# A change to a kernel

A Trainium2 kernel in Tile for eight cores. Each change is traced through the code before it is run; then its result is given, and at the end why.

## The inputs

From the reference program:

~~~python
kernel_name = 'mk_seq_preln_d1_jaxref_r4_cf9b87'
~~~

The reference program's inputs, by name, type and shape, before any split over the cores:

~~~text
L0_attn_input_tensor: bfloat16 [4, 1024, 256]
L0_attn_ln_gamma: bfloat16 [256]
L0_attn_ln_beta: bfloat16 [256]
L0_attn_W_in: bfloat16 [256, 1160]
L0_attn_b_in: bfloat16 [1160]
L0_attn_A_log: bfloat16 [8]
L0_attn_D_skip: bfloat16 [8]
L0_attn_dt_bias: bfloat16 [8]
L0_attn_W_out: bfloat16 [512, 256]
L0_attn_b_out: bfloat16 [256]
L0_ffn_Wr: bfloat16 [8, 256]
L0_ffn_br: bfloat16 [8]
L0_ffn_Wl1: bfloat16 [8, 256, 1024]
L0_ffn_bl1: bfloat16 [8, 1024]
L0_ffn_Wl2: bfloat16 [8, 512, 256]
L0_ffn_bl2: bfloat16 [8, 256]
L0_ffn_biases_N: bfloat16 [8]
~~~

## The kernel

This version passes the check below. Parts that the changes do not touch are left out, as marked.

~~~python
import concourse.bass as bass
from concourse import mybir
from concourse.libnrt import PhysicalAddress
from concourse.replica_groups import get_dma_mask_from_physical, logical_to_physical_core_id
F32 = mybir.dt.float32
BF = mybir.dt.bfloat16
ACT = mybir.ActivationFunctionType
OP = mybir.AluOpType
EPS = 1e-5
CAP = 64
NT = 4
SCHED = """
xs_of 3; bt_copy; fb_copy; tri_a 2; tri_a 1; dec_copy; pdec_copy 1; xw_of 0; xw_of 1; dtx_p 1; exchange;
dtx_p 0; pdec_copy 3; hp_dec 1; ct_mm; ct_copy; st_mm 0; d_mm 2 0; l_exp 2 0; d_mm 1 1; l_exp 1 1;
d_mm 1 0; l_exp 1 0; d_mm 2 1; l_exp 2 1; d_mm 3 0; gram_mm 0; gram_mask 0; m_v 0; h_copy; hb_p 1; dtx_p 2;
st_dec_p 1; bo_swap; dtx_p 3; pdec_copy 2; base_p 0; base_p 1; xw_of 2; d_mm 3 1; l_exp 3 1; l_exp 3 0;
z_mm 0; z_act 0; in_mm 0; ti 0 0; m_v 1; ti 0 1; z_mm 1; z_act 1; in_mm 1; ti 1 0; loads; ti 1 1; y_mm 0;
yo_mm 0; y_gate 0; y_mm 1; yo_mm 1; y_gate 1; t_mm 0; yt_copy 0; gram_mm 2; gram_mask 2; m_v 2; t_mm 1;
yt_copy 1; o_mm 0; x_add 0; bn 0; aggr 0; o_mm 1; x_add 1; rs_add 0; bn 1; aggr 1; rs_add 1; rs_pow 0;
rs_pow 1; hp_dec 2; n2_of 0; z_mm 3; st_mm 1; v_mm; v_copy; n2_of 1; st_add 1; st_dec_p 2; hp_dec 3;
hb_p 2; base_p 3; z_mm 2; tr_mm 0; nt_s 0; tr_mm 1; nt_s 1; z_act 2; top_mm 0; top_max 0; top_mk 0;
top_sc 0; st_mm 2; rank_mm 0; top_mm 1; top_max 1; rank_pos 0; top_mk 1; slots 0; g_ms 0; g_th 0; y_mm 2;
rank_mm 1; rank_pos 1; slots 1; top_sc 1; g_ew 0; st_add 2; spin1; ga_mm 0 1; xg_s 0 1; ga_mm 0 0;
xg_s 0 0; in_mm 2; ti 2 1; ti 2 0; g_gw 0; hb_v 3; pw 0; base_p 2; ga_mm 1 1; xg_s 1 1; ga_mm 1 0; yo_mm 2;
xg_s 1 0; y_gate 2; in_mm 3; ti 3 1; g_ms 1; ti 3 0; m_v 3; up 0 0 0; sa 0 0 2; z_act 3; g_th 1; sa 0 0 0;
g_ew 1; g_gw 1; pw 1; pt_zero; t_mm 2; yt_copy 2; up 0 1 0; sa 0 1 2; pt_mm 0; pt_copy 0; up 0 0 1;
hT 0 0 0; hT 0 0 2; y_mm 3; up 0 1 1; hT 0 1 2; up 0 3 0; up 0 2 0; sa 0 2 0; sa 0 1 0; sa 0 2 2; sa 0 3 0;
hT 0 1 0; pt_mm 1; down 0 0; yo_mm 3; ys 0 0; pt_copy 1; o_mm 2; x_add 2; y_gate 3; bn 2; up 0 4 0;
sa 0 4 2; sa 0 3 2; sa 0 4 0; up 0 3 1; gt_mm 0; gt_copy 0; up 0 2 1; hT 0 2 2; aggr 2; up 0 4 1; hT 0 4 2;
rs_add 2; hT 0 3 0; hT 0 2 0; rs_pow 2; n2_of 2; hT 0 4 0; hT 0 3 2; down 0 1; ys 0 1; t_mm 3; yt_copy 3;
up 0 5 1; up 0 5 0; sa 0 5 2; sa 0 5 0; scat 0 0; tr_mm 2; nt_v 2; o_mm 3; x_add 3; bn 3; down 0 2; ys 0 2;
top_mm 2; top_max 2; aggr 3; top_mk 2; rs_add 3; top_sc 2; hT 0 5 0; rs_pow 3; down 0 4; ys 0 4; up 0 6 0;
sa 0 6 0; rank_mm 2; rank_pos 2; n2_of 3; g_ms 2; slots 2; hT 0 5 2; g_th 2; up 0 7 1; down 0 3; ys 0 3;
tr_mm 3; nt_s 3; sa 0 6 2; up 0 6 1; hT 0 6 0; ga_mm 2 0; xg_s 2 0; top_mm 3; top_max 3; top_mk 3;
top_sc 3; hT 0 6 2; ga_mm 2 1; scat 0 1; xg_s 2 1; up 0 7 0; sa 0 7 0; rank_mm 3; rank_pos 3; g_ms 3;
slots 3; g_ew 2; down 0 5; ys 0 5; g_th 3; down 0 6; scat 0 2; ys 0 6; sa 0 7 2; ga_mm 3 1; xg_v 3 1;
hT 0 7 0; cnt_mm; scat 0 3; cnt_copy; g_ew 3; g_gw 2; hT 0 7 2; g_gw 3; pw 2; ga_mm 3 0; scat 0 4;
scat 0 5; scat 0 6; xg_s 3 0; up 1 0 0; sa 1 0 2; sa 1 0 0; up 1 0 1; hT 1 0 2; cnt_max; hT 1 0 0;
down 0 7; ys 0 7; up 1 1 0; gt_mm 1; gt_copy 1; pt_mm 2; scat 0 7; pt_copy 2; x2 0; up 1 1 1; down 1 0;
ys 1 0; sa 1 1 0; sa 1 1 2; hT 1 1 0; hT 1 1 2; overflow; pw 3; send 0; up 1 4 0; up 1 3 0; sa 1 3 2;
up 1 2 0; sa 1 2 2; sa 1 3 0; sa 1 2 0; sa 1 4 2; up 1 2 1; hT 1 2 2; up 1 3 1; hT 1 3 0; hT 1 2 0;
hT 1 3 2; up 1 6 0; up 1 5 0; sa 1 5 0; sa 1 5 2; sa 1 6 2; sa 1 4 0; up 1 5 1; hT 1 5 0; pt_mm 3;
down 1 2; ys 1 2; pt_copy 3; up 1 7 0; sa 1 7 0; up 1 6 1; up 1 4 1; hT 1 4 2; hT 1 5 2; hT 1 4 0;
hT 1 6 2; up 1 7 1; down 1 3; ys 1 3; down 1 1; ys 1 1; sa 1 7 2; sa 1 6 0; hT 1 7 2; hT 1 6 0; hT 1 7 0;
scat 1 0; down 1 4; scat 1 1; scat 1 2; ys 1 4; down 1 5; scat 1 3; ys 1 5; down 1 6; ys 1 6; down 1 7;
scat 1 4; scat 1 5; scat 1 6; ys 1 7; scat 1 7; x2 1; send 1"""
ORDERED = {mybir.EngineType.PE, mybir.EngineType.Activation, mybir.EngineType.DVE, mybir.EngineType.Pool}
def input_shard_spec():
    return {"L0_attn_input_tensor": (("core_a", "core_b"), "hbm", None)}
def kernel(tc, ins, outs):
    nc = tc.nc
    V, S, G, PE = nc.vector, nc.scalar, nc.gpsimd, nc.tensor
    out = outs[0]
    x = ins["L0_attn_input_tensor"]
    W_in, W_out = ins["L0_attn_W_in"], ins["L0_attn_W_out"]
    Wl1, Wl2 = ins["L0_ffn_Wl1"], ins["L0_ffn_Wl2"]
    with (
        tc.sbuf_pool(name="const", bufs=1) as cp,
        tc.sbuf_pool(name="work", bufs=2) as wp,
        tc.psum_pool(name="ps", bufs=1) as pp,
    ):
        def ps_t():
            return pp.tile([128, 1024], BF, tag="pt", name="pt", bufs=2)
        def ps_m(shape=(128, 512)):
            return pp.tile(list(shape), F32, tag="mm", name="mm", bufs=6)
        x_sb = cp.tile([128, NT, 256], BF, name="x_sb")
# ... lines 67 to 69 left out
        w_in = cp.tile([128, 2, 1160], BF, name="w_in")
        w_inv = W_in[:, :].rearrange("(k p) n -> p k n", p=128)
        nc.scalar.dma_start(out=w_in[:, :, 512:1160], in_=w_inv[:, :, 512:1160])
        vec = cp.tile([4, 128], BF, name="vec")
        nc.sync.dma_start(out=vec[0:2, :], in_=ins["L0_attn_ln_gamma"][:].rearrange("(k p) -> k p", p=128))
        nc.sync.dma_start(out=vec[2:4, :], in_=ins["L0_attn_ln_beta"][:].rearrange("(k p) -> k p", p=128))
        srow = cp.tile([1, 32], BF, name="srow")
        nc.sync.dma_start(out=srow[:, 0:8], in_=ins["L0_attn_A_log"][:].unsqueeze(0))
        nc.sync.dma_start(out=srow[:, 8:16], in_=ins["L0_attn_D_skip"][:].unsqueeze(0))
        hp = cp.tile([128, 256], BF, name="hp")
        V.memset(hp[:], 0.0)
        PT = cp.tile([128, 2, 2, 8, 128], BF, name="PT")
        PTv = PT[:].rearrange("p h i (q r) t -> p (h i q) r t", r=2)
        G.memset(PTv[64:128, :, 0, :], 0.0)
        ones = cp.tile([128, 512], BF, name="ones")
        V.memset(ones[:], 1.0)
        o128 = ones[:, 0:128]
        mhalf = cp.tile([128, 4], F32, name="mhalf")
        V.memset(mhalf[:], -0.5)
        one1 = cp.tile([128, 1], F32, name="one1")
        V.memset(one1[:], 0.0)
        brow = cp.tile([128, 1160], BF, name="brow")
        V.memset(brow[:], 0.0)
        nc.sync.dma_start(out=brow[0:1, :], in_=ins["L0_attn_b_in"][:].unsqueeze(0))
        nc.sync.dma_start(out=brow[1:2, 1152:1160], in_=ins["L0_attn_dt_bias"][:].unsqueeze(0))
        w_cc = cp.tile([128, 2, 128], BF, name="w_cc")
        b_cc = cp.tile([128, 128], BF, name="b_cc")
        V.memset(b_cc[:], 0.0)
        for g in range(2):
            nc.sync.dma_start(out=w_cc[:, :, g * 64 : (g + 1) * 64], in_=w_inv[:, :, 1088:1152])
            nc.sync.dma_start(out=b_cc[0:1, g * 64 : (g + 1) * 64], in_=ins["L0_attn_b_in"][1088:1152].unsqueeze(0))
        nc.sync.dma_start(out=w_in[:, :, 0:512], in_=w_inv[:, :, 0:512])
        w_out = cp.tile([128, 4, 256], BF, name="w_out")
        nc.sync.dma_start(out=w_out[:], in_=W_out[:, :].rearrange("(k p) n -> p k n", p=128))
        bl2 = cp.tile([8, 256], BF, name="bl2")
        nc.sync.dma_start(out=bl2[:], in_=ins["L0_ffn_bl2"][:, :])
        bl2s = cp.tile([8, 256], BF, name="bl2s")
        def swapped(t):
            return [t[e ^ 1 : (e ^ 1) + 1, :] for e in range(8)]
        for e, row in enumerate(swapped(ins["L0_ffn_bl2"])):
            nc.sync.dma_start(out=bl2s[e : e + 1, :], in_=row)
        wl1 = cp.tile([128, 8, 2, 1024], BF, name="wl1")
        wl2 = cp.tile([128, 8, 4, 256], BF, name="wl2")
        def load_experts(q, part):
            if part & 1:
                nc.sync.dma_start(
                    out=wl1[:, 2 * q : 2 * q + 2, :, :],
                    in_=Wl1[2 * q : 2 * q + 2, :, :].rearrange("e (k p) n -> p e k n", p=128),
                )
            if part & 2:
                nc.sync.dma_start(
                    out=wl2[:, 2 * q : 2 * q + 2, :, :],
                    in_=Wl2[2 * q : 2 * q + 2, :, :].rearrange("e (k p) n -> p e k n", p=128),
                )
        vec2 = cp.tile([64, 128], BF, name="vec2")
        wr = cp.tile([16, 256], BF, name="wr")
        bo = cp.tile([128, 288], BF, name="bo")
        V.memset(bo[:], 0.0)
        nc.sync.dma_start(out=bo[0:1, 0:256], in_=ins["L0_attn_b_out"][:].unsqueeze(0))
        nc.sync.dma_start(out=bo[0:1, 256:264], in_=ins["L0_ffn_br"][:].unsqueeze(0))
        nc.sync.dma_start(out=bo[0:1, 264:272], in_=ins["L0_ffn_br"][:].unsqueeze(0))
        nc.sync.dma_start(out=bo[1:2, 264:272], in_=ins["L0_ffn_biases_N"][:].unsqueeze(0))
        nc.sync.dma_start(out=wr[0:8, :], in_=ins["L0_ffn_Wr"][:, :])
        for e, row in enumerate(swapped(ins["L0_ffn_Wr"])):
# ... lines 134 to 136 left out
        ident = cp.tile([128, 128], BF, name="ident")
        triU = cp.tile([128, 128], BF, name="triU")
        triS = cp.tile([128, 128], BF, name="triS")
        m1 = cp.tile([128, 128], BF, name="m1")
        triX = cp.tile([128, 128, 8], BF, name="triX")
        iotaX = cp.tile([128, 8, 64], BF, name="iotaX")
        st = cp.tile([128, NT, 6], F32, name="st")
        mv = cp.tile([128, NT, 2], F32, name="mv")
        rv = cp.tile([128, NT], F32, name="rv")
        u = cp.tile([128, NT, 256], BF, name="u")
        nT = cp.tile([128, 2, 512], BF, name="nT")
        vcol = cp.tile([128, 4], F32, name="vcol")
        bc = cp.tile([128, 16], F32, name="bc")
        eA = cp.tile([128, 8], F32, name="eA")
        D_bc = cp.tile([128, 8], BF, name="D_bc")
        dmy = cp.tile([128, 1], F32, name="dmy")
        dt = cp.tile([128, NT, 8], F32, name="dt")
        a = cp.tile([128, NT, 8], BF, name="a")
        ecs = cp.tile([128, 152], F32, name="ecs")
        dtw = cp.tile([128, 2, NT, 8], F32, name="dtw")
        xwF = cp.tile([128, NT, 8, 64], BF, name="xwF")
        DI = cp.tile([128, 8, 128], BF, name="DI")
        xs = cp.tile([128, NT, 8, 64], BF, name="xs")
        xw = cp.tile([128, 3, 8, 64], BF, name="xw")
        dtx = cp.tile([128, NT, 8, 64], BF, name="dtx")
        Bt = cp.tile([128, NT, 64], BF, name="Bt")
        BT = cp.tile([64, 512], BF, name="BT")
        CT = cp.tile([128, 512], BF, name="CT")
        dec = cp.tile([128, NT, 4], F32, name="dec")
        pdec = cp.tile([128, NT, 4], F32, name="pdec")
        H = cp.tile([128, 3, 256], F32, name="H")
        hb = cp.tile([128, NT, 256], BF, name="hb")
        Fb = cp.tile([128, 256], BF, name="Fb")
        aU = cp.tile([128, NT, 128, 8], BF, name="aU")
        M = cp.tile([128, NT, 8, 128], BF, name="M")
        sz = cp.tile([128, NT, 512], BF, name="sz")
        r1 = cp.tile([128, NT], F32, name="r1")
        nm1 = cp.tile([128, NT], F32, name="nm1")
        base = cp.tile([128, NT, 256], F32, name="base")
        vcol2 = cp.tile([128, 64], F32, name="vcol2")
        wrT = cp.tile([128, 2, 2, 16], BF, name="wrT")
        x1 = cp.tile([128, NT, 256], F32, name="x1")
        n2 = cp.tile([128, NT, 256], BF, name="n2")
        ga = [[cp.tile([128, 4, 512], BF, name=f"ga{hf}{j}") for j in range(2)] for hf in range(2)]
        def x2_of(c):
            return ga[c // 2][0][:, 0, c % 2 * 256 : c % 2 * 256 + 256]
        s2 = cp.tile([128, NT, 6], F32, name="s2")
        m2 = cp.tile([128, NT, 2], F32, name="m2")
        def spin(n, w=512):
            pw = ps_m()
            for _ in range(n):
                PE.matmul(pw[:, 0:w], lhsT=o128, rhs=ones[:, 0:w], start=True, stop=True)
        def spin_in(t, n):
            for _ in range(n):
                PE.matmul(t[:, 0:512], lhsT=o128, rhs=ones[:], start=True, stop=True)
        def tok(k, c):
            return nT[:, k, c * 128 : (c + 1) * 128]
        def proj(dst, c, lo, hi):
            PE.matmul(dst, lhsT=tok(0, c), rhs=w_in[:, 0, lo:hi], start=True, stop=False)
            PE.matmul(dst, lhsT=tok(1, c), rhs=w_in[:, 1, lo:hi], start=False, stop=False)
            PE.matmul(dst, lhsT=o128, rhs=brow[:, lo:hi], start=False, stop=True)
        def rows(t):
            return t.rearrange("p h d -> p (h d)")
        def route(logical, target):
            src, dst = logical_to_physical_core_id(logical), logical_to_physical_core_id(target)
            return PhysicalAddress.from_phys(dst), get_dma_mask_from_physical(src, dst)
# ... lines 203 to 206 left out
        ):
# ... lines 208 to 214 left out
            for c in range(NT):
                V.bn_stats(out=st[:, c, :], in_=x_sb[:, c, :])
                if c % 2:
# ... lines 218 to 220 left out
                    V.tensor_scalar(out=rv[:, hs], in0=mv[:, hs, 1], scalar1=1.0 + EPS, scalar2=EPS * EPS,
                                    op0=OP.mult, op1=OP.add)
                    G.tensor_tensor(out=rv[:, hs], in0=rv[:, hs], in1=mhalf[:, 0:2], op=OP.pow)
            spin(6)
# ... lines 225 to 229 left out
            V.tensor_copy(out=bc[:], in_=pb[:, 0:16])
            V.tensor_copy(out=D_bc[:], in_=pb[:, 8:16])
            V.tensor_scalar(out=r1[:], in0=mv[:, :, 1], scalar1=EPS, scalar2=None, op0=OP.add)
            S.activation(out=eA[:], in_=bc[:, 0:8], func=ACT.Exp)
            S.activation(out=dmy[:], in_=eA[:, 0:1], func=ACT.Softplus)
            G.tensor_copy(out=triX[:], in_=triU[:].unsqueeze(2).to_broadcast([128, 128, 8]))
            G.tensor_tensor(out=DI[:], in0=ident[:].unsqueeze(1).to_broadcast([128, 8, 128]),
                            in1=D_bc[:].unsqueeze(2).to_broadcast([128, 8, 128]), op=OP.mult)
            G.affine_select(out=triS[:], in_=o128, compare_op=OP.is_gt, fill=0.0, base=0,
# ... lines 239 to 259 left out
            def x_proj(c):
                px[c] = ps_m()
                proj(px[c][:], c, 512, 1024)
# ... lines 263 to 287 left out
            def ec(b, c):
                return ecs[:, 32 * b + 8 * c : 32 * b + 8 * c + 8]
            def a_tri(q, c):
                q.tensor_tensor(out=aU[:, c], in0=triX[:], in1=a[:, c, :].unsqueeze(1).to_broadcast([128, 128, 8]),
                                op=OP.mult)
# ... lines 293 to 296 left out
            def d_mats(c):
                Ls[c] = wp.tile([128, 8, 128], BF, name="L", bufs=4)
                for g in range(2):
                    pD = ps_m()
                    PE.matmul(pD[:], lhsT=m1[:], rhs=aU[:, c, 64 * g : 64 * g + 64, :].rearrange("p t h -> p (t h)"),
                              start=True, stop=True)
                    S.activation(out=Ls[c][:, :, 64 * g : 64 * g + 64], in_=pD[:].rearrange("p (t h) -> p h t", h=8),
                                 func=ACT.Exp)
# ... lines 305 to 310 left out
            def xw_final(c):
                V.tensor_tensor(out=xwF[:, c], in0=px[c][:].rearrange("p (h d) -> p h d", h=8),
                                in1=dtw[:, 0, c, :].unsqueeze(2).to_broadcast([128, 8, 64]), op=OP.mult)
            def xs_copy(c):
                S.copy(out=rows(xs[:, c]), in_=px[c][:])
            def xw_chunk(c):
                G.tensor_tensor(out=xw[:, c], in0=xs[:, c],
                                in1=dtw[:, 1, c, :].unsqueeze(2).to_broadcast([128, 8, 64]), op=OP.mult)
            def dtx_of(c):
                G.tensor_tensor(out=dtx[:, c], in0=xs[:, c],
                                in1=dt[:, c, :].unsqueeze(2).to_broadcast([128, 8, 64]), op=OP.mult)
# ... lines 322 to 330 left out
            def final_state(c):
                for g in range(2):
                    PE.matmul(pF[64 * g : 64 * g + 64, 0:256], lhsT=Bt[:, c, :],
                              rhs=rows(xwF[:, c, 4 * g : 4 * g + 4, :]), start=(c == 0), stop=(c == 3))
# ... lines 335 to 342 left out
            rs = cp.tile([128, NT], F32, name="rs")
            n2T = cp.tile([128, NT, 2, 128], BF, name="n2T")
            mx = cp.tile([128, NT, 8], F32, name="mx")
            mk = cp.tile([128, NT, 8], BF, name="mk")
            sc = cp.tile([128, NT, 8], F32, name="sc")
            pos = cp.tile([128, NT, 8], BF, name="pos")
            ms = cp.tile([128, NT, 8], F32, name="ms")
            sS = cp.tile([128, NT], F32, name="sS")
            th = cp.tile([128, NT, 8], F32, name="th")
            gw = cp.tile([128, NT, 8], BF, name="gw")
            P = cp.tile([128, NT, 8, 64], BF, name="P")
            gT = cp.tile([8, 2, 2, 128], BF, name="gT")
            cnt = cp.tile([1, 32], F32, name="cnt")
            top = cp.tile([1, 8], F32, name="top")
            over = cp.tile([1, 1], mybir.dt.int32, name="over")
            ps_of, sb_of = {}, {}
            def pm(key):
                ps_of[key] = ps_m()
                return ps_of[key]
            def p_t(key):
                ps_of[key] = ps_t()
                return ps_of[key]
            def sb(key, shape, bufs, dt_=BF):
                sb_of[key] = wp.tile(shape, dt_, name=key[0], bufs=bufs)
                return sb_of[key]
            def h4(t):
                return t.rearrange("p (h d) -> p h d", h=4)
            def h8(t):
                return t.rearrange("p (h d) -> p h d", h=8)
            F = {}
            def piece(f):
                F[f.__name__] = f
                return f
            @piece
            def fb_copy():
                S.copy(out=Fb[:], in_=pF[:, 0:256])
            @piece
            def bt_copy():
                S.copy(out=BT[:], in_=pB[0:64, :])
            @piece
            def dec_copy():
                for g in range(2):
                    ps = slice(64 * g, 64 * g + 64)
                    V.tensor_copy(out=dec[ps], in_=ecs[ps, 64:96].rearrange("p (c h) -> p c h", h=8)[:, :, 4 * g : 4 * g + 4])
            @piece
            def pdec_copy(c):
                for g in range(2):
                    ps = slice(64 * g, 64 * g + 64)
                    G.tensor_copy(out=pdec[ps, c], in_=ecs[ps, 120 + 8 * c + 4 * g : 124 + 8 * c + 4 * g])
            @piece
            def tri_a(c):
                a_tri(V, c)
            @piece
            def loads():
                V.tensor_copy(out=wl1[0:1, 2:8:2, 0, 0:1], in_=Fb[0:1, 0:3].unsqueeze(2))
                V.tensor_copy(out=wl2[0:1, 0:8:2, 0, 0:1], in_=Fb[0:1, 0:4].unsqueeze(2))
                load_experts(0, 2)
                for q in (1, 2, 3):
                    load_experts(q, 3)
            @piece
            def exchange():
                for arm in tc.SwitchCoreId([mybir.EngineType.Pool], n=128):
                    if arm.logical % 2:
                        cc.wait_inc(cc.sems[4], route(arm.logical - 1, arm.logical)[1].bit_count(), acquire=[hp[:]])
                    else:
                        pa, mask = route(arm.logical, arm.logical + 1)
                        cc.remote_dma(hp[:], Fb[:], remote_sem=cc.sems[4], pid=pa.pnc, routing_id=pa.rid,
                                      dma_engine_mask=mask)
            @piece
            def ct_mm():
                p = pm("ct")
                for k in range(2):
                    PE.matmul(p[:], lhsT=w_cc[:, k, :], rhs=nT[:, k, :], start=(k == 0), stop=False)
                PE.matmul(p[:], lhsT=b_cc[:], rhs=ones[:], start=False, stop=True)
            @piece
            def ct_copy():
                S.copy(out=CT[:], in_=ps_of["ct"][:])
            @piece
            def xs_of(c):
                xs_copy(c)
            @piece
            def xw_of(c):
                xw_chunk(c)
            @piece
            def dtx_p(c):
                dtx_of(c)
            @piece
            def d_mm(c, g):
                PE.matmul(pm(("d", c, g))[:], lhsT=m1[:],
                          rhs=aU[:, c, 64 * g : 64 * g + 64, :].rearrange("p t h -> p (t h)"), start=True, stop=True)
            @piece
            def l_exp(c, g):
                if c not in Ls:
                    Ls[c] = wp.tile([128, 8, 128], BF, name="L", bufs=4)
                S.activation(out=Ls[c][:, :, 64 * g : 64 * g + 64],
                             in_=ps_of["d", c, g][:].rearrange("p (t h) -> p h t", h=8), func=ACT.Exp)
            @piece
            def base_a(c):
                S.activation(out=base[:, c, :], in_=x_sb[:, c, :], func=ACT.Identity, scale=r1[:, c : c + 1],
                             bias=nm1[:, c : c + 1])
            @piece
            def base_p(c):
                G.tensor_scalar(out=base[:, c, :], in0=x_sb[:, c, :], scalar1=r1[:, c : c + 1],
                                scalar2=nm1[:, c : c + 1], op0=OP.mult, op1=OP.add)
            @piece
            def z_mm(c):
                proj(pm(("z", c))[:], c, 0, 512)
            @piece
            def z_act(c):
                S.activation(out=sz[:, c, :], in_=ps_of["z", c][:], func=ACT.Silu)
            @piece
            def gram_mm(c):
                p = pm(("g", c))
                for j in range(2):
                    cs = slice((c + j) * 128, (c + j + 1) * 128)
                    PE.matmul(p[:, j * 128 : j * 128 + 128], lhsT=BT[:, cs], rhs=CT[0:64, cs], start=(j == 0),
                              stop=(j == 1))
            @piece
            def gram_mask(c):
                g2 = sb(("Gm", c), [128, 2, 128], 2)
                V.tensor_tensor(out=g2[:], in0=ps_of["g", c][:, 0:256].rearrange("p (j t) -> p j t", j=2),
                                in1=triU[:].unsqueeze(1).to_broadcast([128, 2, 128]), op=OP.mult)
            def m_mul(q, c):
                q.tensor_tensor(out=M[:, c, :, :], in0=Ls[c][:],
                                in1=sb_of["Gm", c // 2 * 2][:, c % 2, :].unsqueeze(1).to_broadcast([128, 8, 128]), op=OP.mult)
            @piece
            def m_v(c):
                m_mul(V, c)
            @piece
            def m_p(c):
                m_mul(G, c)
            @piece
            def st_mm(c):
                p = pm(("s", c))
                for g in range(2):
                    PE.matmul(p[64 * g : 64 * g + 64, 0:256], lhsT=Bt[:, c, :],
                              rhs=rows(xw[:, c, 4 * g : 4 * g + 4, :]), start=True, stop=True)
            @piece
            def h_copy():
                V.tensor_copy(out=H[:, 0, :], in_=ps_of["s", 0][:, 0:256])
            def st_dec(q, c):
                q.tensor_tensor(out=sb(("hd", c), [128, 4, 64], 3, F32)[:], in0=h4(H[:, c - 1, :]),
                                in1=dec[:, c, :].unsqueeze(2).to_broadcast([128, 4, 64]), op=OP.mult)
            @piece
            def st_dec_v(c):
                st_dec(V, c)
            @piece
            def st_dec_p(c):
                st_dec(G, c)
            @piece
            def st_add(c):
                V.tensor_tensor(out=H[:, c, :], in0=rows(sb_of["hd", c][:]), in1=ps_of["s", c][:, 0:256], op=OP.add)
            @piece
            def hp_dec(c):
                G.tensor_tensor(out=sb(("ht", c), [128, 4, 64], 3, F32)[:], in0=h4(hp[:]),
                                in1=pdec[:, c, :].unsqueeze(2).to_broadcast([128, 4, 64]), op=OP.mult)
            def make_hb(q, c):
                q.tensor_tensor(out=hb[:, c, :], in0=rows(sb_of["ht", c][:]), in1=H[:, c - 1, :], op=OP.add)
            @piece
            def hb_v(c):
                make_hb(V, c)
            @piece
            def hb_p(c):
                make_hb(G, c)
            @piece
            def in_mm(c):
                cs = slice(c * 128, (c + 1) * 128)
                for g in range(2):
                    ps = slice(64 * g, 64 * g + 64)
                    st_in = hb[ps, c, :] if c else hp[ps, :]
                    PE.matmul(pm(("i", c, g))[:, 0:256], lhsT=CT[ps, cs], rhs=st_in, start=True, stop=True)
            @piece
            def ti(c, g):
                if ("ti", c) not in sb_of:
                    sb(("ti", c), [128, 8, 64], 4)
                V.tensor_tensor(out=sb_of["ti", c][:, 4 * g : 4 * g + 4, :], in0=h4(ps_of["i", c, g][:, 0:256]),
                                in1=ec(0, c)[:, 4 * g : 4 * g + 4].unsqueeze(2).to_broadcast([128, 4, 64]), op=OP.mult)
            @piece
            def y_mm(c):
                p = pm(("y", c))
                for h in range(8):
                    PE.matmul(p[:, h * 64 : (h + 1) * 64], lhsT=DI[:, h, :], rhs=xs[:, c, h, :], start=(h == 0), stop=False)
                for h in range(8):
                    PE.matmul(p[:, h * 64 : (h + 1) * 64], lhsT=M[:, c, h, :], rhs=dtx[:, c, h, :], start=False, stop=False)
            @piece
            def yo_mm(c):
                PE.matmul(ps_of["y", c][:], lhsT=ident[:], rhs=rows(sb_of["ti", c][:]), start=False, stop=True)
            @piece
            def y_gate(c):
                V.tensor_tensor(out=sb(("yg", c), [128, 512], 4)[:], in0=ps_of["y", c][:], in1=sz[:, c, :], op=OP.mult)
            @piece
            def t_mm(c):
                p = p_t(("t", c))
                for k in range(4):
                    PE.transpose(p[:, k * 128 : (k + 1) * 128], sb_of["yg", c][:, k * 128 : (k + 1) * 128], ident[:])
            @piece
            def yt_copy(c):
                S.copy(out=rows(sb(("yT", c), [128, 4, 128], 4)[:]), in_=ps_of["t", c][:, 0:512])
            @piece
            def o_mm(c):
                p = pm(("o", c))
                for k in range(4):
                    PE.matmul(p[:, 0:256], lhsT=sb_of["yT", c][:, k, :], rhs=w_out[:, k, :], start=(k == 0), stop=False)
                PE.matmul(p[:, 0:256], lhsT=o128, rhs=bo[:, 0:256], start=False, stop=True)
            @piece
            def x_add(c):
                V.tensor_tensor(out=x1[:, c, :], in0=ps_of["o", c][:, 0:256], in1=base[:, c, :], op=OP.add)
            @piece
            def bn(c):
                V.bn_stats(out=s2[:, c, :], in_=x1[:, c, :])
            @piece
            def aggr(c):
                V.bn_aggr(out=m2[:, c, :], in_=s2[:, c, :])
            @piece
            def rs_add(c):
                V.tensor_scalar(out=rs[:, c : c + 1], in0=m2[:, c, 1:2], scalar1=EPS, scalar2=None, op0=OP.add)
            @piece
            def rs_pow(c):
                G.tensor_tensor(out=rs[:, c : c + 1], in0=rs[:, c : c + 1], in1=mhalf[:, 0:1], op=OP.pow)
            @piece
            def n2_of(c):
                V.tensor_scalar(out=n2[:, c, :], in0=x1[:, c, :], scalar1=m2[:, c, 0:1], scalar2=rs[:, c : c + 1],
                                op0=OP.subtract, op1=OP.mult)
            @piece
            def v_mm():
                p = p_t("v")
                PE.transpose(p[:, 0:64], vec2[:, :], ident[0:64, 0:64])
                for k in range(2):
                    PE.transpose(p[:, 64 + k * 16 : 80 + k * 16], wr[:, k * 128 : (k + 1) * 128], ident[0:16, 0:16])
            @piece
            def v_copy():
                p = ps_of["v"]
                V.tensor_copy(out=vcol2[:], in_=p[:, 0:64])
                V.tensor_copy(out=wrT[:].rearrange("p k o (b e) -> p (k o) b e", b=2),
                              in_=p[:, 64:96].rearrange("p (k e) -> p k e", k=4).unsqueeze(2).to_broadcast([128, 4, 2, 8]))
            @piece
            def bo_swap():
                v = bo[0:2, 256:288].rearrange("p (o q h) -> p o q h", o=2, h=2)
                for h in range(2):
                    G.tensor_copy(out=v[:, 1, :, h], in_=v[:, 0, :, 1 - h])
            @piece
            def tr_mm(c):
                p = p_t(("n", c))
                for k in range(2):
                    PE.transpose(p[:, k * 128 : (k + 1) * 128], n2[:, c, k * 128 : (k + 1) * 128], ident[:])
            def nt_copy(q, c):
                q(out=n2T[:, c], in_=ps_of["n", c][:, 0:256].rearrange("p (k t) -> p k t", k=2))
            @piece
            def nt_s(c):
                nt_copy(S.copy, c)
            @piece
            def nt_v(c):
                nt_copy(V.tensor_copy, c)
            @piece
            def top_mm(c):
                o = pm(("r", c))[:, 0:16]
                PE.matmul(o, lhsT=o128, rhs=bo[:, 256 + c % 2 * 16 : 272 + c % 2 * 16], start=True, stop=False)
                for k in range(2):
                    PE.matmul(o, lhsT=n2T[:, c, k, :], rhs=wrT[:, k, c % 2, :], start=False, stop=(k == 1))
            @piece
            def top_max(c):
                V.max(out=mx[:, c, :], in_=ps_of["r", c][:, 8:16])
            @piece
            def top_mk(c):
                V.tensor_tensor(out=mk[:, c, :], in0=ps_of["r", c][:, 8:16], in1=mx[:, c, 1:2].to_broadcast([128, 8]),
                                op=OP.is_ge)
            @piece
            def top_sc(c):
                V.tensor_copy(out=sc[:, c, :], in_=ps_of["r", c][:, 0:8])
            @piece
            def rank_mm(c):
                PE.matmul(pm(("k", c))[:, 0:8], lhsT=triS[:], rhs=mk[:, c, :], start=True, stop=True)
            @piece
            def rank_pos(c):
                V.scalar_tensor_tensor(out=pos[:, c, :], in0=mk[:, c, :], scalar=-256.0, in1=ps_of["k", c][:, 0:8],
                                       op0=OP.mult, op1=OP.add)
            @piece
            def cnt_mm():
                PE.matmul(pm("cnt")[:, 0:32], lhsT=o128, rhs=rows(mk[:]), start=True, stop=True)
            @piece
            def cnt_copy():
                V.tensor_copy(out=cnt[:], in_=ps_of["cnt"][0:1, 0:32])
            @piece
            def cnt_max():
                V.max(out=top[:], in_=cnt[:])
                V.tensor_scalar(out=over[:], in0=top[:, 0:1], scalar1=CAP + 0.5, scalar2=None, op0=OP.is_gt)
            @piece
            def slots(c):
                V.tensor_tensor(out=P[:, c], in0=iotaX[:], in1=pos[:, c, :].unsqueeze(2).to_broadcast([128, 8, 64]),
                                op=OP.is_equal)
            @piece
            def g_ms(c):
                V.scalar_tensor_tensor(out=ms[:, c, :], in0=sc[:, c, :], scalar=-0.5, in1=mk[:, c, :],
                                       op0=OP.mult, op1=OP.mult, accum_out=sS[:, c : c + 1])
            @piece
            def g_th(c):
                S.activation(out=th[:, c, :], in_=sc[:, c, :], func=ACT.Tanh, bias=sS[:, c : c + 1])
            @piece
            def g_ew(c):
                V.tensor_scalar(out=th[:, c, :], in0=th[:, c, :], scalar1=0.5, scalar2=0.5, op0=OP.mult, op1=OP.add)
            @piece
            def g_gw(c):
                V.tensor_tensor(out=gw[:, c, :], in0=th[:, c, :], in1=mk[:, c, :], op=OP.mult)
            @piece
            def ga_mm(c, k):
                hf, i = c // 2, c % 2
                if (hf, "xg") not in sb_of:
                    sb_of[hf, "xg"] = wp.tile([128, 2, 4, 4, 64], BF, name="xg")
                p = ps_of["xg", c, k] = pp.tile([128, 512], F32, tag="pt", name="pg", bufs=2)
                PE.matmul(p[:], lhsT=n2[:, c, k * 128 : (k + 1) * 128], rhs=rows(P[:, c]), start=True, stop=True)
            def xg_copy(q, c, k):
                xv = sb_of[c // 2, "xg"][:, k].rearrange("p q (h i) s -> p (q h) i s", i=2)
                q(out=xv[:, :, c % 2, :], in_=ps_of["xg", c, k][:].rearrange("p (e c) -> p e c", e=8))
            @piece
            def xg_s(c, k):
                xg_copy(S.copy, c, k)
            @piece
            def xg_v(c, k):
                xg_copy(V.tensor_copy, c, k)
            @piece
            def pw(c):
                G.tensor_tensor(out=P[:, c], in0=P[:, c], in1=gw[:, c, :].unsqueeze(2).to_broadcast([128, 8, 64]),
                                op=OP.mult)
            @piece
            def pt_zero():
                G.memset(PTv[0:64, :, 1, :], 0.0)
            @piece
            def pt_mm(c):
                p = p_t(("p", c))
                for q in range(4):
                    PE.transpose(p[:, q * 128 : (q + 1) * 128], P[:, c, 2 * q : 2 * q + 2, :].rearrange("p h s -> p (h s)"), ident[:])
            @piece
            def pt_copy(c):
                i = c % 2
                for h in range(2):
                    ps = slice(64 * h, 64 * h + 64)
                    S.copy(out=PTv[ps, 8 * (c // 2) + 4 * i : 8 * (c // 2) + 4 * i + 4, h, :],
                           in_=ps_of["p", c][ps, 0:512].rearrange("p (q t) -> p q t", q=4))
            @piece
            def gt_mm(hf):
                p = ps_of["gt", hf] = pp.tile([128, 1024], BF, tag="mm", name="gtp", bufs=6)
                for i in range(2):
                    PE.transpose(p[0:8, i * 128 : (i + 1) * 128], gw[:, 2 * hf + i, :], ident[:])
            @piece
            def gt_copy(hf):
                S.copy(out=gT[:, hf].rearrange("p i t -> p (i t)"), in_=ps_of["gt", hf][0:8, 0:256])
            @piece
            def up(hf, e, b):
                bs = slice(1, 3) if e % 2 else slice(0, 4, 3)
                xe = sb_of[hf, "xg"][:, :, e // 2, bs, :]
                p = pm(("u", hf, e, b))
                for m in range(4):
                    for k in range(2):
                        PE.matmul(p[:, m * 128 : (m + 1) * 128],
                                  lhsT=wl1[:, e, k, 512 * b + m * 128 : 512 * b + (m + 1) * 128],
                                  rhs=xe[:, k], start=(k == 0), stop=(k == 1))
            @piece
            def sa(hf, e, m0):
                for m in (m0, m0 + 1):
                    j = e * 8 + m
                    S.activation(out=sb(("sa", hf, e, m), [128, 128], 8)[:], in_=ps_of["u", hf, e, 0][:, m * 128 : (m + 1) * 128],
                                 func=ACT.Silu, bias=vcol2[:, j : j + 1])
            @piece
            def hT(hf, e, m0):
                if ("hT", hf, e) not in sb_of:
                    sb(("hT", hf, e), [128, 4, 128], 6)
                for m in (m0, m0 + 1):
                    j = e * 8 + m
                    V.scalar_tensor_tensor(out=sb_of["hT", hf, e][:, m, :], in0=ps_of["u", hf, e, 1][:, m * 128 : (m + 1) * 128],
                                           scalar=vcol2[:, j + 4 : j + 5], in1=sb_of["sa", hf, e, m][:], op0=OP.add,
                                           op1=OP.mult)
            @piece
            def down(hf, e):
                p = ps_of["dn", hf, e] = pp.tile([128, 512], F32, tag="pt", name="pd", bufs=2)
                for m in range(4):
                    PE.matmul(p[:, 0:256], lhsT=sb_of["hT", hf, e][:, m, :], rhs=wl2[:, e, m, :], start=(m == 0), stop=(m == 3))
            @piece
            def ys(hf, e):
                S.copy(out=sb(("ys", hf, e), [128, 256], 8)[:], in_=ps_of["dn", hf, e][:, 0:256])
            @piece
            def scat(hf, e):
                if e == 0:
                    p = pm(("acc", hf))
                    for i in range(2):
                        PE.matmul(p[:, i * 256 : i * 256 + 256], lhsT=gT[:, hf, i, :], rhs=(bl2, bl2s)[i][:], start=(i == 0), stop=False)
                p = ps_of["acc", hf]
                for i in range(2):
                    PE.matmul(p[:, i * 256 : i * 256 + 256], lhsT=PT[:, hf, i, e ^ i, :], rhs=sb_of["ys", hf, e][:],
                              start=False, stop=(e == 7 and i == 1))
            @piece
            def x2(hf):
                V.tensor_tensor(out=ga[hf][0][:, 0, :], in0=ps_of["acc", hf][:],
                                in1=x1[:, 2 * hf : 2 * hf + 2, :].rearrange("p c d -> p (c d)"), op=OP.add)
            @piece
            def spin1():
                spin(1)
            def overflow():
                def ps_o():
                    return pp.tile([128, 512], F32, tag="pt", name="po", bufs=2)
                over_r = nc.values_load(over[:, :], min_val=0, max_val=1)
                with tc.If(over_r > 0):
                    iotaY = aU[:, 0, 0:64, :].rearrange("p t h -> p (t h)").rearrange("p (e s) -> p e s", e=8)
                    V.tensor_scalar(out=iotaY, in0=iotaX[:], scalar1=float(CAP), scalar2=None, op0=OP.add)
                    P2 = aU[:, 1].rearrange("p t h -> p (t h)").rearrange("p (i e s) -> p i e s", i=2, e=8)
                    xg2 = M[:, 0:2].rearrange("p a (z k) (i s) -> p (a z) k i s", k=2, i=2)
# ... lines 748 to 752 left out
                    for hf in range(2):
                        dst = (lambda c: x1[:, c, :]) if hf else x2_of
                        for i in range(2):
                            c = 2 * hf + i
                            V.tensor_tensor(out=P2[:, i], in0=iotaY,
                                            in1=pos[:, c, :].unsqueeze(2).to_broadcast([128, 8, 64]),
                                            op=OP.is_equal)
                            for k in range(2):
# ... lines 761 to 802 left out
            ov = out[:, :, :].rearrange("b s d -> (b s) d").rearrange("(r c p) d -> p r c d", r=8, p=128)
            def send(hf):
                for arm in tc.SwitchCoreId([mybir.EngineType.Pool, mybir.EngineType.SP], n=128):
                    r = arm.logical % 8
# ... lines 807 to 823 left out
~~~

## The check

Each version is built for the chip and then run in the instruction-level simulator with its race detector on. The run must end, and the outputs must be finite and agree with the reference within bounds. A version can fail by a data race, a semaphore race, a deadlock, NaN or inf, wrong values, a read of memory that it has not written, or a refusal by the build. The simulator fills memory that was never written with NaN and refuses most reads of bytes that still belong to an earlier tile. Tile gives a tile its slot at its first write; tiles of one tag take their slots in the order in which the code first writes them, while other ready work may be reordered; a deadlock over slots is found when the kernel is built.

## Change 1, to the kernel above

~~~diff
--- before.py
+++ after.py
@@ -10,40 +10,40 @@
 CAP = 64
 NT = 4
 SCHED = """
-xs_of 3; bt_copy; fb_copy; tri_a 2; tri_a 1; dec_copy; pdec_copy 1; xw_of 0; xw_of 1; dtx_p 1; exchange;
-dtx_p 0; pdec_copy 3; hp_dec 1; ct_mm; ct_copy; st_mm 0; d_mm 2 0; l_exp 2 0; d_mm 1 1; l_exp 1 1;
-d_mm 1 0; l_exp 1 0; d_mm 2 1; l_exp 2 1; d_mm 3 0; gram_mm 0; gram_mask 0; m_v 0; h_copy; hb_p 1; dtx_p 2;
-st_dec_p 1; bo_swap; dtx_p 3; pdec_copy 2; base_p 0; base_p 1; xw_of 2; d_mm 3 1; l_exp 3 1; l_exp 3 0;
-z_mm 0; z_act 0; in_mm 0; ti 0 0; m_v 1; ti 0 1; z_mm 1; z_act 1; in_mm 1; ti 1 0; loads; ti 1 1; y_mm 0;
-yo_mm 0; y_gate 0; y_mm 1; yo_mm 1; y_gate 1; t_mm 0; yt_copy 0; gram_mm 2; gram_mask 2; m_v 2; t_mm 1;
-yt_copy 1; o_mm 0; x_add 0; bn 0; aggr 0; o_mm 1; x_add 1; rs_add 0; bn 1; aggr 1; rs_add 1; rs_pow 0;
-rs_pow 1; hp_dec 2; n2_of 0; z_mm 3; st_mm 1; v_mm; v_copy; n2_of 1; st_add 1; st_dec_p 2; hp_dec 3;
-hb_p 2; base_p 3; z_mm 2; tr_mm 0; nt_s 0; tr_mm 1; nt_s 1; z_act 2; top_mm 0; top_max 0; top_mk 0;
-top_sc 0; st_mm 2; rank_mm 0; top_mm 1; top_max 1; rank_pos 0; top_mk 1; slots 0; g_ms 0; g_th 0; y_mm 2;
-rank_mm 1; rank_pos 1; slots 1; top_sc 1; g_ew 0; st_add 2; spin1; ga_mm 0 1; xg_s 0 1; ga_mm 0 0;
-xg_s 0 0; in_mm 2; ti 2 1; ti 2 0; g_gw 0; hb_v 3; pw 0; base_p 2; ga_mm 1 1; xg_s 1 1; ga_mm 1 0; yo_mm 2;
-xg_s 1 0; y_gate 2; in_mm 3; ti 3 1; g_ms 1; ti 3 0; m_v 3; up 0 0 0; sa 0 0 2; z_act 3; g_th 1; sa 0 0 0;
-g_ew 1; g_gw 1; pw 1; pt_zero; t_mm 2; yt_copy 2; up 0 1 0; sa 0 1 2; pt_mm 0; pt_copy 0; up 0 0 1;
-hT 0 0 0; hT 0 0 2; y_mm 3; up 0 1 1; hT 0 1 2; up 0 3 0; up 0 2 0; sa 0 2 0; sa 0 1 0; sa 0 2 2; sa 0 3 0;
-hT 0 1 0; pt_mm 1; down 0 0; yo_mm 3; ys 0 0; pt_copy 1; o_mm 2; x_add 2; y_gate 3; bn 2; up 0 4 0;
-sa 0 4 2; sa 0 3 2; sa 0 4 0; up 0 3 1; gt_mm 0; gt_copy 0; up 0 2 1; hT 0 2 2; aggr 2; up 0 4 1; hT 0 4 2;
-rs_add 2; hT 0 3 0; hT 0 2 0; rs_pow 2; n2_of 2; hT 0 4 0; hT 0 3 2; down 0 1; ys 0 1; t_mm 3; yt_copy 3;
-up 0 5 1; up 0 5 0; sa 0 5 2; sa 0 5 0; scat 0 0; tr_mm 2; nt_v 2; o_mm 3; x_add 3; bn 3; down 0 2; ys 0 2;
-top_mm 2; top_max 2; aggr 3; top_mk 2; rs_add 3; top_sc 2; hT 0 5 0; rs_pow 3; down 0 4; ys 0 4; up 0 6 0;
-sa 0 6 0; rank_mm 2; rank_pos 2; n2_of 3; g_ms 2; slots 2; hT 0 5 2; g_th 2; up 0 7 1; down 0 3; ys 0 3;
-tr_mm 3; nt_s 3; sa 0 6 2; up 0 6 1; hT 0 6 0; ga_mm 2 0; xg_s 2 0; top_mm 3; top_max 3; top_mk 3;
-top_sc 3; hT 0 6 2; ga_mm 2 1; scat 0 1; xg_s 2 1; up 0 7 0; sa 0 7 0; rank_mm 3; rank_pos 3; g_ms 3;
-slots 3; g_ew 2; down 0 5; ys 0 5; g_th 3; down 0 6; scat 0 2; ys 0 6; sa 0 7 2; ga_mm 3 1; xg_v 3 1;
-hT 0 7 0; cnt_mm; scat 0 3; cnt_copy; g_ew 3; g_gw 2; hT 0 7 2; g_gw 3; pw 2; ga_mm 3 0; scat 0 4;
-scat 0 5; scat 0 6; xg_s 3 0; up 1 0 0; sa 1 0 2; sa 1 0 0; up 1 0 1; hT 1 0 2; cnt_max; hT 1 0 0;
-down 0 7; ys 0 7; up 1 1 0; gt_mm 1; gt_copy 1; pt_mm 2; scat 0 7; pt_copy 2; x2 0; up 1 1 1; down 1 0;
-ys 1 0; sa 1 1 0; sa 1 1 2; hT 1 1 0; hT 1 1 2; overflow; pw 3; send 0; up 1 4 0; up 1 3 0; sa 1 3 2;
-up 1 2 0; sa 1 2 2; sa 1 3 0; sa 1 2 0; sa 1 4 2; up 1 2 1; hT 1 2 2; up 1 3 1; hT 1 3 0; hT 1 2 0;
-hT 1 3 2; up 1 6 0; up 1 5 0; sa 1 5 0; sa 1 5 2; sa 1 6 2; sa 1 4 0; up 1 5 1; hT 1 5 0; pt_mm 3;
-down 1 2; ys 1 2; pt_copy 3; up 1 7 0; sa 1 7 0; up 1 6 1; up 1 4 1; hT 1 4 2; hT 1 5 2; hT 1 4 0;
-hT 1 6 2; up 1 7 1; down 1 3; ys 1 3; down 1 1; ys 1 1; sa 1 7 2; sa 1 6 0; hT 1 7 2; hT 1 6 0; hT 1 7 0;
-scat 1 0; down 1 4; scat 1 1; scat 1 2; ys 1 4; down 1 5; scat 1 3; ys 1 5; down 1 6; ys 1 6; down 1 7;
-scat 1 4; scat 1 5; scat 1 6; ys 1 7; scat 1 7; x2 1; send 1"""
+xs_of 3; fb_copy; bt_copy; tri_a 1; tri_a 2; base_p 3; pdec_copy 1; dtx_p 0; xw_of 0; exchange; bo_swap;
+hp_dec 1; pdec_copy 3; base_p 0; pdec_copy 2; dtx_p 1; dtx_p 2; hp_dec 2; xw_of 1; xw_of 2; xd_p 3; loads;
+ct_mm; ct_copy; d_mm 3 1; l_exp 3 1; d_mm 2 1; d_mm 2 0; l_exp 2 0; l_exp 2 1; gram_mm 0; gram_mask 0;
+d_mm 1 0; st_mm 0; h_copy; m_v 0; hb_v 1; dec_copy; st_dec_p 1; d_mm 1 1; l_exp 1 1; l_exp 1 0; d_mm 3 0;
+l_exp 3 0; in_mm 0; ti 0 1; ti 0 0; m_v 1; z_mm 0; z_act 0; y_mm 0; yo_mm 0; in_mm 1; ti 1 1; ti 1 0;
+y_gate 0; v_mm; v_copy; z_mm 1; z_act 1; y_mm 1; yo_mm 1; y_gate 1; t_mm 0; yt_copy 0; gram_mm 2;
+gram_mask 2; m_v 2; t_mm 1; yt_copy 1; base_a 1; o_mm 0; x_add 0; bn 0; aggr 0; o_mm 1; x_add 1; rs_add 0;
+bn 1; aggr 1; rs_add 1; rs_pow 0; rs_pow 1; xd_p 2; base_p 2; spin1; st_mm 1; st_add 1; n2_of 0; n2_of 1;
+st_dec_p 2; hb_p 2; hp_dec 3; z_mm 3; z_mm 2; tr_mm 0; nt_s 0; st_mm 2; tr_mm 1; nt_s 1; z_act 2; top_mm 0;
+top_max 0; top_mk 0; top_sc 0; g_ms 0; g_th 0; top_mm 1; top_max 1; rank_mm 0; rank_pos 0; top_mk 1;
+slots 0; spin1; y_mm 2; rank_mm 1; rank_pos 1; st_add 2; slots 1; top_sc 1; hb_p 3; pt_zero; dtx_p 3;
+ga_mm 0 1; xg_s 0 1; ga_mm 0 0; xg_s 0 0; in_mm 2; ti 2 1; g_ms 1; ti 2 0; ti_add 2; spin1; ga_mm 1 1;
+xg_s 1 1; ga_mm 1 0; xg_s 1 0; z_act 3; in_mm 3; yo_mm 2; ti 3 0; g_ew 0; ti 3 1; g_gw 0; m_v 3; y_gate 2;
+ti_add 3; pw 0; up 0 1 0; sa 0 1 2; sa 0 1 0; g_th 1; up 0 4 0; sa 0 4 0; up 0 3 0; up 0 0 0; sa 0 0 2;
+sa 0 0 0; t_mm 2; yt_copy 2; sa 0 3 2; up 0 0 1; hT 0 0 2; hT 0 0 0; g_ew 1; up 0 2 0; sa 0 2 0; sa 0 4 2;
+sa 0 3 0; y_mm 3; yo_mm 3; y_gate 3; up 0 1 1; o_mm 2; x_add 2; hT 0 1 0; bn 2; aggr 2; rs_add 2; hT 0 1 2;
+rs_pow 2; down 0 0; t_mm 3; yt_copy 3; sa 0 2 2; up 0 4 1; hT 0 4 0; hT 0 4 2; n2_of 2; up 0 6 0; sa 0 6 0;
+pt_mm 0; pt_copy 0; ys 0 0; sa 0 6 2; up 0 5 0; sa 0 5 0; o_mm 3; x_add 3; bn 3; up 0 2 1; hT 0 2 2;
+g_gw 1; aggr 3; hT 0 2 0; rs_add 3; pw 1; rs_pow 3; down 0 1; tr_mm 2; nt_s 2; sa 0 5 2; ys 0 1; up 0 3 1;
+up 0 7 1; top_mm 2; top_max 2; top_mk 2; hT 0 3 0; hT 0 3 2; down 0 4; ys 0 4; up 0 5 1; pt_mm 1;
+pt_copy 1; rank_mm 2; rank_pos 2; top_sc 2; n2_of 3; slots 2; up 0 6 1; up 0 7 0; gt_mm 0; gt_copy 0;
+sa 0 7 2; tr_mm 3; nt_v 3; hT 0 5 0; hT 0 5 2; g_ms 2; down 0 2; ys 0 2; scat 0 0; ga_mm 2 1; xg_s 2 1;
+g_th 2; top_mm 3; top_sc 3; top_max 3; top_mk 3; hT 0 6 2; hT 0 6 0; g_ew 2; g_ms 3; g_gw 2; down 0 3;
+scat 0 1; ys 0 3; ga_mm 2 0; scat 0 2; xg_s 2 0; sa 0 7 0; pw 2; rank_mm 3; rank_pos 3; slots 3; down 0 5;
+ys 0 5; cnt_mm; cnt_copy; hT 0 7 2; down 0 6; scat 0 3; ys 0 6; ga_mm 3 0; scat 0 4; xg_s 3 0; ga_mm 3 1;
+scat 0 5; scat 0 6; xg_s 3 1; g_th 3; g_ew 3; hT 0 7 0; pt_mm 2; up 1 0 0; sa 1 0 2; up 1 1 0; sa 1 1 2;
+sa 1 0 0; up 1 4 0; sa 1 4 0; sa 1 4 2; up 1 0 1; hT 1 0 2; g_gw 3; hT 1 0 0; cnt_max; pw 3; down 0 7;
+ys 0 7; pt_copy 2; up 1 2 0; sa 1 2 2; sa 1 2 0; sa 1 1 0; up 1 2 1; scat 0 7; x2 0; up 1 7 0; up 1 3 0;
+down 1 0; ys 1 0; gt_mm 1; gt_copy 1; sa 1 3 2; up 1 5 0; sa 1 5 2; up 1 3 1; up 1 1 1; overflow; sa 1 5 0;
+sa 1 3 0; sa 1 7 2; hT 1 2 2; hT 1 2 0; hT 1 1 0; hT 1 1 2; hT 1 3 0; hT 1 3 2; send 0; up 1 4 1; pt_mm 3;
+pt_copy 3; up 1 5 1; hT 1 5 2; hT 1 5 0; up 1 6 0; up 1 7 1; hT 1 7 2; hT 1 4 0; hT 1 4 2; down 1 1;
+ys 1 1; down 1 2; ys 1 2; sa 1 7 0; sa 1 6 0; up 1 6 1; hT 1 6 0; down 1 3; ys 1 3; sa 1 6 2; hT 1 6 2;
+hT 1 7 0; down 1 5; ys 1 5; scat 1 0; down 1 4; scat 1 1; scat 1 2; ys 1 4; down 1 6; ys 1 6; down 1 7;
+scat 1 3; scat 1 4; scat 1 5; scat 1 6; ys 1 7; scat 1 7; x2 1; send 1"""
 ORDERED = {mybir.EngineType.PE, mybir.EngineType.Activation, mybir.EngineType.DVE, mybir.EngineType.Pool}
 def input_shard_spec():
     return {"L0_attn_input_tensor": (("core_a", "core_b"), "hbm", None)}
@@ -481,7 +481,7 @@
             def h_copy():
                 V.tensor_copy(out=H[:, 0, :], in_=ps_of["s", 0][:, 0:256])
             def st_dec(q, c):
-                q.tensor_tensor(out=sb(("hd", c), [128, 4, 64], 3, F32)[:], in0=h4(H[:, c - 1, :]),
+                q.tensor_tensor(out=sb(("hd", c), [128, 4, 64], 2, F32)[:], in0=h4(H[:, c - 1, :]),
                                 in1=dec[:, c, :].unsqueeze(2).to_broadcast([128, 4, 64]), op=OP.mult)
             @piece
             def st_dec_v(c):
@@ -520,10 +520,19 @@
             @piece
             def y_mm(c):
                 p = pm(("y", c))
+                if c < 2:
+                    for h in range(8):
+                        PE.matmul(p[:, h * 64 : (h + 1) * 64], lhsT=DI[:, h, :], rhs=xs[:, c, h, :], start=(h == 0), stop=False)
                 for h in range(8):
-                    PE.matmul(p[:, h * 64 : (h + 1) * 64], lhsT=DI[:, h, :], rhs=xs[:, c, h, :], start=(h == 0), stop=False)
-                for h in range(8):
-                    PE.matmul(p[:, h * 64 : (h + 1) * 64], lhsT=M[:, c, h, :], rhs=dtx[:, c, h, :], start=False, stop=False)
+                    PE.matmul(p[:, h * 64 : (h + 1) * 64], lhsT=M[:, c, h, :], rhs=dtx[:, c, h, :],
+                              start=(c > 1 and h == 0), stop=False)
+            @piece
+            def xd_p(c):
+                G.tensor_tensor(out=sb(("xd", c), [128, 8, 64], 2)[:], in0=xs[:, c],
+                                in1=D_bc[:].unsqueeze(2).to_broadcast([128, 8, 64]), op=OP.mult)
+            @piece
+            def ti_add(c):
+                V.tensor_tensor(out=sb_of["ti", c][:], in0=sb_of["ti", c][:], in1=sb_of["xd", c][:], op=OP.add)
             @piece
             def yo_mm(c):
                 PE.matmul(ps_of["y", c][:], lhsT=ident[:], rhs=rows(sb_of["ti", c][:]), start=False, stop=True)
@@ -537,7 +546,7 @@
                     PE.transpose(p[:, k * 128 : (k + 1) * 128], sb_of["yg", c][:, k * 128 : (k + 1) * 128], ident[:])
             @piece
             def yt_copy(c):
-                S.copy(out=rows(sb(("yT", c), [128, 4, 128], 4)[:]), in_=ps_of["t", c][:, 0:512])
+                S.copy(out=rows(sb(("yT", c), [128, 4, 128], 3)[:]), in_=ps_of["t", c][:, 0:512])
             @piece
             def o_mm(c):
                 p = pm(("o", c))
~~~

### Trace

1. Diff inventory.
- `SCHED`: whole order replaced. It touches the order of first writes in the tags "mm" (6 banks), "pt" (2 banks), "sa" (8 slots), "hT" (6) and "ys" (8). `loads`, `bo_swap` and `base_p` move earlier, `hb_v 1`, `hb_p 3`, `base_a 1` and `nt_s 2` change engine, and `xd_p 2/3` and `ti_add 2/3` are new.
- `st_dec`: tag "hd" goes from 3 to 2 slots.
- `y_mm`: the DI matmuls run only for c < 2, and the start flag moves for c > 1.
- `xd_p`, `ti_add`: new pieces, tag "xd", 2 slots of [128, 8, 64] BF, added into "ti".
- `yt_copy`: tag "yT" goes from 4 to 3 slots.

2. "hd" with 2 slots: only `st_dec_p 1` and `st_dec_p 2` appear, so there are two tiles and no reuse. Closed by the schedule itself.

3. "yT" with 3 slots: yT 3 takes the slot of yT 0, whose only reader, `o_mm 0`, stands far earlier. Space: xd adds 2 x 1024 bytes per partition. hd gives back 1024 (256 fp32) and yT gives back 1024 (512 BF), so net growth is 0.

4. `y_mm` for c = 2 and 3: does the group start correctly? `start=(c > 1 and h == 0)` is true on the first M matmul only. The later heads write disjoint columns of that bank with the written-bits clear, and the Trainium skill's PSUM page says such a matmul overwrites. `yo_mm` then adds ti. For c < 2 the DI matmul at h = 0 starts and the M matmuls accumulate. The D term for c > 1 arrives as xs * D_bc through ti, so the arithmetic agrees.

5. `xd_p`: GpSimd reads `xs` and `D_bc`, both SBUF, and writes SBUF, which is legal. `xs_of 3` precedes `xd_p 3`. `ti_add 2` stands after both `ti 2 1` and `ti 2 0` and before `yo_mm 2`. `ti_add 3` stands after both `ti 3` pieces and before `yo_mm 3`. Each writer precedes its reader.

6. Moved reads. `dec_copy` precedes `st_dec_p 1`. `pdec_copy 1/2/3` each precede their `hp_dec`. `h_copy` precedes `hb_v 1`, and `st_add 2` precedes `hb_p 3`. `base_p 0`, `base_a 1`, `base_p 2` and `base_p 3` precede the four `x_add`. `bo_swap` precedes `top_mm`, and `v_copy` precedes `top_mm 0`. The writer of `nm1` lies in the parts left out, and no printed piece writes it.

7. "mm" banks in the front part: the fullest point is z3, s2, r1, y2, k1, which is 5 of 6. `rank_pos 1`, `st_add 2` and `top_sc 1` release three of them. No cycle up to `up 0 1 0`.

8. Tag "sa": `sb(("sa", hf, e, m), [128, 128], 8)` makes one tile per m, so each `sa` piece takes 2 slots and 4 pieces fill the tag. Only the matching `hT` reads them, so one `hT` piece frees one pair. The nth `sa` therefore needs n-4 earlier releases.
The new order of `sa` is: 012, 010, 040, 002, 000, 032, 020, 042, 030, 022, 060, 062, 050. The order of `hT` is: 002, 000, 010, 012, 040, 042, 022, 020, then 030.

9. Is the fifth piece, `sa 0 0 0`, already stuck? It needs one release. `hT 0 0 2` needs `up 0 0 1`, which stands on PE behind `t_mm 2`. That needs `y_gate 2` and a "pt" slot, and neither depends on `sa 0 0 0`. So oversubscription in the text alone is not a cycle. The passing order does the like: its `sa 0 3 2` is ninth and waits for `hT 0 2 2`, whose inputs do not need it.

10. The thirteenth piece, `sa 0 5 0`, needs the ninth release, `hT 0 3 0`. On DVE the text has `rs_add 3; ... top_max 2; top_mk 2; hT 0 3 0`. `top_max 2` reads the bank of `top_mm 2`, which reads `n2T[:, 2]`, now written by `nt_s 2` on ScalarE. ScalarE's order is `sa 0 6 2; ... sa 0 5 0; ... nt_s 2`.
So, if each engine keeps the code's order, `sa 0 5 0` waits for `hT 0 3 0`, behind `top_max 2`, behind `nt_s 2`, behind `sa 0 5 0`. That is a closed ring. The old order used `nt_v 2` on DVE, where the ring does not exist.

11. Does that depend on strict order? `ORDERED` names PE, Activation, DVE and Pool, but the lines that use it are left out. If ready work could be reordered, `nt_s 2` might pass `sa 0 5 0`. The rest of the order therefore needs testing without that assumption.

12. Count at `overflow`, which holds `with tc.If(over_r > 0):`. An If is scheduled as one unit that outside instructions do not interleave with. Pieces before it in the new order:
- `sa` for hf 0: 16 pieces. For hf 1: 102, 112, 100, 140, 142, 122, 120, 110, 132, 152, which is 10. Total 26.
- `hT` for hf 0: 16 pieces. For hf 1: only 102 and 100. Total 18.
Outstanding at the If: 8 pieces, 16 tiles, in 8 slots. `sa 1 2 0` is the 23rd and needs release 19, which is `hT 1 2 2`. The text puts that after `overflow`: `overflow; sa 1 5 0; sa 1 3 0; sa 1 7 2; hT 1 2 2`.
So the ScalarE work ahead of the block needs slots that only DVE work behind the block frees.

13. Same count for the passing order, as a test of the reading: before its `overflow` stand 16 + 4 `sa` pieces (102, 100, 110, 112) and 16 + 4 `hT` pieces. Nothing is outstanding there, so the reading does not condemn the passing version.

14. Could slack elsewhere hide it? At the same point the "mm" tag holds u121, u170, u130, u150, u131 and u111, exactly 6 of 6, so the banks just fit. The "sa" tag is twice over its size. The body of `overflow` is partly left out and is not needed for this count.

15. Remaining places, briefly. "hT" has 6 slots, and the seventh tile, e = 6, needs `down 0 0`, which stands much earlier on PE. "xd" has two tiles in two slots. No read of unwritten bytes was found.

16. Weighing. The arithmetic, the new pieces and the smaller tags hold. Two slot cycles in "sa" stand: the ring through `nt_s 2` under strict engine order, and the 16 tiles needed in 8 slots at the If. The first is met earlier. Both are of the same kind, and a slot deadlock is found when the kernel is built. The forecast is a deadlock over the "sa" slots.

Verdict before the run: it deadlocks (chance of passing: 7 in 100).

### Result

The version deadlocked.

~~~text
concourse.bass_interp.DeadlockException: Deadlock detected!
Tile sa_1032 (needed by I-1033, InstActivation from kernel.py::712) is waiting for a slot of tag 'sa' (without tag= or offset=, a tile's tag is its name) of pool 'work' (bufs=8); all of that tag's slots are held by sa_1006, sa_1008, sa_1019, sa_1021, sa_889, sa_891, sa_925, sa_927.
If the tiles on a line above must be live at the same time, raise bufs= for their tag or give some of them another tag.
Core 0, ins I-1035, InstActivation from kernel.py::712 deadlocked waiting for instruction I-1033, InstActivation from kernel.py::712 to start in instruction I-1035
Core 0, ins I-1071, InstTensorCopy from kernel.py::598 deadlocked waiting for instruction I-1035, InstActivation from kernel.py::712 to start in instruction I-1071
Core 0, ins I-1073, InstActivation from kernel.py::712 deadlocked waiting for instruction I-1035, InstActivation from kernel.py::712 to start in instruction I-1073
Core 0, ins I-1073, InstActivation from kernel.py::712 deadlocked waiting for instruction I-1071, InstTensorCopy from kernel.py::598 to start in instruction I-1073
Core 0, ins I-1077, InstTensorCopy from kernel.py::730 deadlocked waiting for instruction I-1075, InstActivation from kernel.py::712 to start in instruction I-1077
Core 0, ins I-1098, InstMatmult from kernel.py::610 deadlocked waiting for
~~~

## Trying a fix

Step 10 names the first ring: `I-1033` and `I-1035` fit `sa 0 5 0`, `I-1071` fits `nt_s 2`. Step 12 gives the next: 16 tiles in 8 slots. Sixteen `sa` slots close both; narrowing `ti` pays their 2048 bytes. The message is cut.

~~~diff
--- before.py
+++ after.py
@@ -515,5 +515,5 @@
             def ti(c, g):
                 if ("ti", c) not in sb_of:
-                    sb(("ti", c), [128, 8, 64], 4)
+                    sb(("ti", c), [128, 8, 64], 2)
                 V.tensor_tensor(out=sb_of["ti", c][:, 4 * g : 4 * g + 4, :], in0=h4(ps_of["i", c, g][:, 0:256]),
                                 in1=ec(0, c)[:, 4 * g : 4 * g + 4].unsqueeze(2).to_broadcast([128, 4, 64]), op=OP.mult)
@@ -710,5 +710,5 @@
                 for m in (m0, m0 + 1):
                     j = e * 8 + m
-                    S.activation(out=sb(("sa", hf, e, m), [128, 128], 8)[:], in_=ps_of["u", hf, e, 0][:, m * 128 : (m + 1) * 128],
+                    S.activation(out=sb(("sa", hf, e, m), [128, 128], 16)[:], in_=ps_of["u", hf, e, 0][:, m * 128 : (m + 1) * 128],
                                  func=ACT.Silu, bias=vcol2[:, j : j + 1])
             @piece
~~~

Before the If at most 8 pieces, 16 tiles, are live, exactly the new slots. Behind it `sa 1 5 0` waits only for `hT 1 2 2`, which needs nothing later. Eight more slots cost 2048 bytes and two fewer `ti` slots return 2048; `ti` 2 and 3 reuse slots read by the early `yo_mm` 0 and 1. The "mm" tag stands at 6 of 6 at the If, so left-out lines of `overflow` are the main risk. Chance of passing: 86 in 100.

The patched version passed the check.

The run confirms that 16 `sa` slots with 2 `ti` slots build and pass in the simulator; it was not run on a chip. The patch cures the fault for the check and keeps the new `SCHED` whole. It gives up slack in `ti`: tile 2 now waits for `yo_mm 0`, tile 3 for `yo_mm 1`. "waits only for `hT 1 2 2`" holds for the slot; `sa 1 5 0` also needs `up 1 5 0`. Neither hunk was tested alone.

## Why change 1 failed

The rule, from the message, is that a tile waits until its tag has a free slot, so, where an engine keeps the code's order, a producer that meets a full tag must not stand ahead, on its engine, of work that the next release needs.

The original kernel also has 8 slots, but there ten `hT` pieces precede `sa 0 5 2` and `sa 0 5 0`, and `nt_v 2` keeps that copy off ScalarE.

On a chip. The build stops while the instructions are being ordered, so no program exists and nothing reaches a chip.

The trace in hindsight. Step 10 decided it, with step 8's count. The printed part of the message shows the slot wait and the ScalarE part of the ring; the part from `nt_s 2` through `top_max 2` to `hT 0 3 0` is read from the code. Step 1's list of pieces that change engine is incomplete: `nt_v 3` and `xg_s 3 1` change engine too.

Step 11's doubt about `ORDERED`, whose use is left out, is settled for ScalarE here: I-1073 waits for I-1071, which waits for I-1035. Step 7's bank count ignores the left-out opening projections.

Step 12's second fault recounts correctly: 26 `sa` pieces less 18 `hT` pieces leave 8 pieces, 16 tiles, against 8 slots at `overflow`. The failing run stopped before it. The patched version still has that order, but its 16 slots just hold the 16 tiles.

To carry over. When a reorder moves producers ahead of the consumers that free a small tag, count tiles taken less tiles released at each producer. Then follow the next release through each engine's order, since moving one copy to another engine can close the ring.
